# A change to a kernel

A Trainium2 kernel in raw Bass. Each change is traced through the code before it is run; then its result is given, and at the end why.

## The inputs

From the reference program:

~~~python
kernel_name = 'mk_sandwich_d1_jaxref_r8_b4273a'
_drawn_inputs = setup_inputs
def setup_inputs(seed: int=0):
    np.random.seed(seed)
    _w = jnp.asarray
    def _L0_attn_setup():
        import jax, jax.numpy as jnp
        import numpy as np
        B, S, D = (2, 256, 128)
        H = 16
        HD = D // H
        THETA = 1000.0
        SCALE = 0.02
        def _rope(t, cos, sin):
            even = t[..., ::2]
            odd = t[..., 1::2]
            return jnp.concatenate([even * cos - odd * sin, odd * cos + even * sin], axis=-1)
        key = jax.random.key(seed)
        k0, k1, k2, k3, k4 = jax.random.split(key, 5)
        x = jax.random.normal(k0, (B, S, D), dtype=jnp.float32)
        wq = SCALE * jax.random.normal(k1, (D, D), dtype=jnp.float32)
        wk = SCALE * jax.random.normal(k2, (D, HD), dtype=jnp.float32)
        wv = SCALE * jax.random.normal(k3, (D, HD), dtype=jnp.float32)
        wo = SCALE * jax.random.normal(k4, (D, D), dtype=jnp.float32)
        return {'x': x, 'wq': wq, 'wk': wk, 'wv': wv, 'wo': wo}
    _L0_attn_in = _L0_attn_setup()
    def _L0_ffn_setup():
        import jax, jax.numpy as jnp
        import numpy as np
        DIM = 128
        def _reference_tuple_inner(x, W_r, W_k, W_v, mu_r, mu_k):
            B, T, C = x.shape
            x_prev = jnp.concatenate([jnp.zeros((B, 1, C), x.dtype), x[:, :-1, :]], axis=1)
            xr = mu_r * x + (1.0 - mu_r) * x_prev
            xk = mu_k * x + (1.0 - mu_k) * x_prev
            r = jax.nn.sigmoid(jnp.einsum('btc,dc->btd', xr, W_r))
            k = jnp.einsum('btc,dc->btd', xk, W_k)
            k_act = jnp.square(jax.nn.relu(k))
            out = r * jnp.einsum('btc,dc->btd', k_act, W_v)
            new_state = x[:, -1, :]
            return (out, new_state)
        key = jax.random.key(seed)
        ks = jax.random.split(key, 6)
        B, T, C = (8, 256, DIM)
        x = jax.random.normal(ks[0], (B, T, C), dtype=jnp.float32)
        s = 1.0 / np.sqrt(C)
        W_r = jax.random.uniform(ks[1], (C, C), jnp.float32, -s, s)
        W_k = jax.random.uniform(ks[2], (C, C), jnp.float32, -s, s)
        W_v = jax.random.uniform(ks[3], (C, C), jnp.float32, -s, s)
        mu_r = jax.random.uniform(ks[4], (C,), jnp.float32)
        mu_k = jax.random.uniform(ks[5], (C,), jnp.float32)
        return {'x': x, 'W_r': W_r, 'W_k': W_k, 'W_v': W_v, 'mu_r': mu_r, 'mu_k': mu_k}
    _L0_ffn_in = _L0_ffn_setup()
    _d = {'L0_attn_x': _L0_attn_in['x'], 'L0_attn_wq': _L0_attn_in['wq'], 'L0_attn_wk': _L0_attn_in['wk'], 'L0_attn_wv': _L0_attn_in['wv'], 'L0_attn_wo': _L0_attn_in['wo'], 'L0_ffn_W_r': _L0_ffn_in['W_r'], 'L0_ffn_W_k': _L0_ffn_in['W_k'], 'L0_ffn_W_v': _L0_ffn_in['W_v'], 'L0_ffn_mu_r': _L0_ffn_in['mu_r'], 'L0_ffn_mu_k': _L0_ffn_in['mu_k']}
    _x0 = _d['L0_attn_x']
    _d['L0_attn_x'] = jax.random.normal(jax.random.fold_in(jax.random.key(seed), 1), (4, 1024, 128), dtype=_x0.dtype)
    del _x0
    return _d
def setup_inputs(seed=0):
    import zlib
    import numpy as np
    out = dict(_drawn_inputs(seed))
    spreads = {}
    factors = {}
    for name, (base, spread) in spreads.items():
        noise = np.random.default_rng([zlib.crc32(name.encode()), seed]).standard_normal(out[name].shape)
        drawn = base * np.exp(spread * noise) if base else spread * noise
        out[name] = jnp.asarray(drawn.astype(out[name].dtype))
    for name, factor in factors.items():
        out[name] = (out[name] * factor).astype(out[name].dtype)
    return out
~~~

## The kernel

This version passes the check below. Parts that the changes do not touch are left out, as marked.

~~~python
import itertools
from contextlib import ExitStack
import numpy as np
import concourse.bass as bass
from concourse import mybir
F32 = mybir.dt.float32
BF16 = mybir.dt.bfloat16
ALU = mybir.AluOpType
ACT = mybir.ActivationFunctionType
P = 128
B, S, D = 4, 1024, 128
H, HD = 16, 8
THETA = 1000.0
EPS = 1e-5
NT = S // P
HALF = S // 2
G = H // 4
SCALE = 1.0 / float(np.sqrt(HD))
NEG = -1e30
Q_PARTS = ((0, 0, 3), (3, 0, 2), (5, 0, 1))
K_PARTS = ((0, 3), (3, 2), (5, 1))
SIX = 6
KROWS = HD * SIX
ROWS = KROWS + 3
QT = 64
VW = 32
P_RING = 7
S_RING = 3
SIDE_PAIRS = 2
LN_SLOTS = 5
PV_COLS = 256
KV = 5 * HD
W_QA, W_QB, W_KV = 0, 128, 256
W_O, W_R, W_K, W_VF, W_MU = 296, 424, 552, 680, 808
W_COLS = 810
C_ID, C_EPS, C_COS, C_SIN, C_KCOS, C_KSIN = 0, 128, 129, 641, 1153, 1281
C_PICK = 1409
C_COLS = 1473
T_ID, T_ROW, T_MASK, T_Q = 0, 128, 256, 320
T_COLS = 704
BLOCKS = ((0, 4), (4, 8), (4, 6), (6, 8))
def width_of(q, kt):
    first, end = BLOCKS[q]
    return P * (end - max(first, kt))
def main_units(blocks):
    out = []
    for q in blocks:
        for kt in range(BLOCKS[q][1]):
            width = width_of(q, kt)
            if width <= HALF // 2:
                out += [(q, kt, a, 0, 2, width) for a in range(2)]
            else:
                out += [(q, kt, a, r, 1, width) for r in range(2) for a in range(2)]
    return out
GROUP_UNITS = len(main_units((0, 1)))
UNITS = main_units((0, 1)) + main_units((2, 3))
def max_jobs():
    out = []
    for t in range(S // QT):
        n = (t + 1) * QT
        out += [(t, k0, min(n, k0 + HALF)) for k0 in range(0, n, HALF)]
    return out
MAX_JOBS = max_jobs()
ACT_JOBS = ("unit", "kT", "q_sel", "xT", "mT", "y", "nT", "r", "k")
DVE_JOBS = ("max", "qab", "kv", "f", "o_sel")
def last_of_set(i):
    return i + 1 == len(UNITS) or UNITS[i + 1][:2] != UNITS[i][:2]
def first_of_set(i):
    return i == 0 or last_of_set(i - 1)
def set_end(i):
    while not last_of_set(i):
        i += 1
    return i
def on_diagonal(i):
    return UNITS[i][1] >= BLOCKS[UNITS[i][0]][0]
def place_in_set(i):
    at = 0
    while not first_of_set(i):
        i -= 1
        at += UNITS[i][4] * UNITS[i][5]
    return at
def heads_in_set(q, kt):
    return [2 * r + un[2] for un in UNITS if un[:2] == (q, kt) for r in range(un[3], un[3] + un[4])]
SECOND_HALF = [min(i for i, un in enumerate(UNITS) if un[0] == q) for q in (1, 2)]
MAX_END = (max(i for i, job in enumerate(MAX_JOBS) if job[0] * QT < HALF), len(MAX_JOBS) - 1)
LAST_PIECES = [(0, 4), (4, 6), (6, 8)]
LOAD_PARTS = ((0, 1), (1, G))
def pieces(b):
    return [(0, 4), (4, 8)] if b < B - 1 else LAST_PIECES
def pv_parts(q, kt):
    width = width_of(q, kt)
    return [(c, min(c + PV_COLS, width)) for c in range(0, width, PV_COLS)]
def last_pv(b, g, q):
    kt = BLOCKS[q][1] - 1
    return ("pv", b, g, q, kt, pv_parts(q, kt)[-1])
LAST = (B - 1, G - 1, 1)
LATE = 2
def by_parts(b):
    return range(1, len(pieces(b))) if b == B - 1 else range(0)
def blocks_of(b, g, h):
    return (2, 3) if (b, g, h) == LAST else (h,)
def half_of(b, p):
    return pieces(b)[p][0] // 4
def load_part(g):
    return int(g >= LOAD_PARTS[1][0])
POST_KINDS = ("o_norm", "o_mul", "o_sel", "y", "y_stats", "y_rstd", "y_norm", "x1", "x1_stats", "x1_rstd", "x1_norm",
              "nT", "diff", "mix_r", "mix_k", "r", "g_exp", "k", "g_ln", "sq", "g_sum", "g_out", "f", "f_stats", "f_rstd", "f_norm", "out")
PROJECTIONS = (("kv", ()), ("qab", (0,)), ("qab", (1,)))
MOVES = ("q_store", "q_load")
MIXES = ("mix_r", "mix_k")
POOL_LAST = (("f_norm", B - 1, 0), ("out", B - 1, 0))
EITHER = ("x_norm", "o_mul", "y_norm", "x1", "x1_norm", "diff", "mix_r", "mix_k", "g_sum", "sq", "f_norm", "out")
def on_dve(e):
    return e[0] in EITHER and (e[1] == 0 if e[0] == "x_norm" else e[1] == B - 1 and e not in POOL_LAST)
def on_act(e):
    return e[0].endswith("_rstd") and e[1] == (0 if e[0] == "x_rstd" else B - 1)
def PROJ_ORDER(b):
    return [("kv", b), ("qab", b, 0), ("qab", b, 1)]
def halves(b):
    late = LATE if b == B - 1 else G
    return ([(g, h) for g in range(late) for h in range(2)] + [(g, h) for h in range(2) for g in range(late, G)])
def streams(b):
    pv = []
    for g, h in halves(b):
        for q in blocks_of(b, g, h):
            pv += [("pv", b, g, q, kt, c) for kt in range(BLOCKS[q][1]) for c in pv_parts(q, kt)]
            pv.append(("o_copy", b, g, h) if q == h else ("o_part", b, q - 1))
    return {
        "x": [(kind, b, h) for kind in ("x_load", "x_stats", "x_rstd") for h in range(2)]
             + [(kind, b, h) for kind in ("x_norm", "xT") for h in range(2)]
             + list(PROJ_ORDER(b)) + [("prepare", 0)] * (b == 0),
        "k": [("k_split", b, i) for i in range(5)] + [("kT", b, h) for h in range(2)],
        "q sel": [("q_sel", b, h, i) for h in range(2) for i in range(2)] * (b == 0),
        "q": [[("q_split", b, r, i) for i in range(5)] for r in range(2)],
        "q move": [[("q_store", b, h)] + [("q_load", b, h, part) for part in range(b == 0, 2)] for h in range(2)],
        "xres": [("xres_load", b)],
        "max": [("max", b, g, i) for g, h in halves(b) for i in range(len(MAX_JOBS)) if MAX_JOBS[i][0] * QT // HALF == h],
        "close": [e for g, h in halves(b) for e in
                  [("m_join", b, g)] * h + [("m_split", b, g, h), ("mT", b, g, h), ("m_load", b, g, h)]],
        "main": [("unit", b, g, i) for g, h in halves(b) for i in range(len(UNITS))
                 if UNITS[i][0] in blocks_of(b, g, h)],
        "pv": pv,
        "post": [[(kind, b, p) for kind in POST_KINDS if kind != "o_sel" or p in by_parts(b)]
                 for p in range(len(pieces(b)))],
    }
def earlier_group(b, g, by):
    n = G * b + g - by
    return (n // G, n % G)
def later_pieces(b, p):
    return range(p, min(p + 2, len(pieces(b))))
def q_rows(b, g, h, i):
    return [("q_sel", b, h, i)] if b == g == 0 else [("q_load", b, h, load_part(g))]
def needs(e):
    kind, b = e[0], e[1]
    if kind == "unit":
# ... lines 156 to 160 left out
        _, _, g, q, kt, _ = e
# ... lines 162 to 164 left out
        _, _, g, qh = e
# ... lines 166 to 168 left out
        before = earlier_group(b, g, 2)
# ... lines 170 to 184 left out
    if kind == "q_split":
        _, _, r, i = e
        if i == 0:
            return [("qab", b, r), ("q_split", b - 1, r, 4)]
        return [("q_split", b, r, i - 1)] + [("q_store", b - 1, h) for h in range(2)] * (i == 1)
    if kind == "k_split":
        i = e[2]
        if i == 0:
            return [("kv", b), ("k_split", b - 1, 4)]
        return [("k_split", b, i - 1)] + [("kT", b - 1, 1)] * (i == 1)
    if kind == "q_load":
        _, _, h, part = e
        return [("q_store", b, h), ("unit", b - 2, LOAD_PARTS[part][1] - 1, GROUP_UNITS - 1)]
    if kind == "q_store":
        return [("q_split", b, r, 4) for r in range(2)] + [("q_load", b - 1, e[2], part) for part in range(b == 1, 2)]
    if kind == "q_sel":
        return [("q_split", b, r, 4) for r in range(2)]
    if kind == "kT":
        return [("k_split", b, 4), ("unit", b - 2, 3, GROUP_UNITS - 1)]
    own = e[1:]
    before = (b - 1, half_of(b, e[2])) if kind in POST_KINDS else None
    if kind in ("xT", "x_norm", "x_stats", "x_rstd"):
        before = (b - 1, e[2])
# ... lines 208 to 249 left out
def after(e):
    return {("qab", 0, 1): [("q_split", 0, 0, 0)], ("kT", 0, 0): [("q_split", 0, 1, 1)],
            ("kT", 0, 1): [("q_split", 0, 0, 3)], ("q_split", 0, 0, 2): [("q_split", 0, 1, 0)],
            ("q_sel", 0, 1, 0): [("max", 0, 0, 5)], ("x_stats", 1, 1): [("max", 0) + divmod(STATS1_AFTER, len(MAX_JOBS))],
            ("kv", 1): [("m_join", 0, 0)], ("qab", 1, 0): [("m_join", 0, 0)]}.get(e, [])
def steps(e):
    kind, b = e[0], e[1]
# ... lines 257 to 265 left out
        return [("pe", 20 + (k1 - k0) / 2.4 + own, 210), ("dve", 70 + 2 * (k1 - k0) / 0.96, 150)]
    if kind == "k_split":
        return [("pool", ((750, 900, 680, 880, 750) if b == 0 else (400, 550, 430, 550, 560))[e[2]], 80)]
    if kind == "q_sel":
        return [("pe", 660 if e[2] + e[3] else 300, 200), EVICT]
    if e == ("x_load", 0, 0) or e == ("x_load", 0, 1):
        return [("act", 100, 4000 + 300 * e[2])]
# ... lines 273 to 279 left out
    if kind in POST_KINDS:
        t0, t1 = pieces(b)[e[2]]
        share = (t1 - t0) / 4
    costs = DVE_STEPS[kind] if on_dve(e) else ACT_RSTD if on_act(e) else STEPS[kind]
    return [(engine, time * share, tail) for engine, time, tail in costs]
SP_ISSUE = 700
RSTD = [("pool", 1400, 90)]
ACT_RSTD = [("act", 700, 180)]
LN_STATS = [("dve", 1250, 150)]
LN_NORM = [("pool", 2400, 80)]
EVICT = ("act", 480, 180)
STEPS = {
    "x_rstd": RSTD, "y_rstd": RSTD, "x1_rstd": RSTD, "f_rstd": RSTD,
    "x_stats": LN_STATS, "y_stats": LN_STATS, "x1_stats": LN_STATS, "f_stats": LN_STATS,
    "x_norm": LN_NORM, "y_norm": LN_NORM, "x1_norm": LN_NORM, "f_norm": LN_NORM,
    "o_copy": [("act", 480, 180), ("sp", 4 * SP_ISSUE, 2300)],
    "o_part": [("act", 320, 180)], "o_sel": [("pe", 1750, 250), ("act", 1050, 200), ("dve", 620, 150)],
    "m_join": [("dve", 130, 150)], "m_split": [("pool", 1150, 80)],
    "mT": [("pe", 170, 200), ("act", 160, 180)], "m_load": [("sp", 2.4 * SP_ISSUE, 2300)],
    "x_load": [("act", 100, 3500)], "xres_load": [("sp", SP_ISSUE, 4500)],
    "xT": [("pe", 550, 250), EVICT], "nT": [("pe", 550, 250), EVICT],
    "y": [("pe", 900, 250), EVICT], "r": [("pe", 900, 250), ("act", 960, 180)],
    "diff": [("pool", 1050, 80)], "mix_r": [("pool", 2300, 80)], "mix_k": [("pool", 2300, 80)],
    "k": [("pe", 900, 250), EVICT], "f": [("pe", 900, 250), ("dve", 600, 150)],
    "g_exp": [EVICT], "g_ln": [EVICT], "g_sum": [("pool", 1270, 80)], "g_out": [EVICT],
    "kv": [("pe", 1800, 250), ("dve", 600, 150)], "kT": [("pe", 400, 200), EVICT], "qab": [("pe", 1800, 250), ("dve", 1200, 150)],
    "q_store": [("sp", 3 * SP_ISSUE, 3700)], "q_load": [("sp", 2 * SP_ISSUE, 4200)],
    "prepare": [("pool", 200, 200)],
    "o_norm": [("act", 1050, 200)], "o_mul": [("pool", 1270, 80)], "x1": [("pool", 1280, 80)],
    "sq": [("pool", 1150, 80)], "out": [("pool", 1280, 80), ("sp", SP_ISSUE, 2300)],
}
DVE_NORM = [("dve", 1000, 150)]
DVE_STEPS = {
# ... lines 313 to 316 left out
}
class Planner:
    def __init__(self):
        self.free = {n: 0.0 for n in ("pe", "act", "dve", "pool", "sp")}
        self.free["pe"] = float(PE_START)
        self.done = {}
        self.pair_free = [0.0] * SIDE_PAIRS
        self.slot_free = [0.0] * S_RING
        self.pairs = self.slots = 0
        self.units = self.sets = self.n_warm = 0
        self.set_free, self.out_free = [], 0.0
        self.stats = []
        self.mode = None
        self.beside_last, self.last_time = None, 0
    def ready(self, e):
# ... lines 332 to 337 left out
            t = max(t, self.done[n])
        if any(n not in self.done for n in after(e)):
            return None
        if e[0].endswith("_stats") and len(self.stats) >= LN_SLOTS:
            old = self.stats[-LN_SLOTS]
            norm = (old[0][:-6] + "_norm",) + old[1:]
            if norm not in self.done:
# ... lines 345 to 360 left out
    def beside(self, e, t):
        return e[0] == "unit" and self.beside_last not in (None, UNITS[e[3]][2]) and t <= self.free["pe"]
    def take(self, e):
# ... lines 364 to 386 left out
                self.out_free = t
        if e[0] == "pv" and e[5] == pv_parts(e[3], e[4])[-1]:
            self.set_free.append(t)
        if e[0] == "unit":
            self.units += 1
            self.sets += last_of_set(e[3])
        if e[0].endswith("_stats"):
            self.stats.append(e)
        self.done[e] = t
    def order(self, queues):
        out = []
        queues = {n: list(q) for n, q in queues.items()}
        while any(queues.values()):
            now = self.free["pe"]
            while True:
                waiting = []
                for rank, q in enumerate(queues.values()):
# ... lines 404 to 409 left out
                    if t is not None and t <= now + AHEAD[engine]:
                        waiting.append((max(t, self.free[engine]), rank, q))
                if not waiting:
                    break
# ... lines 414 to 440 left out
    def warm(self, gap):
        own_bank = not self.set_free or ("o_part", B - 1, len(LAST_PIECES) - 1) in self.done
        if not own_bank and (self.slots < S_RING or self.slot_free[self.slots % S_RING] > self.free["pe"] - SLOT_GAP):
            return None
        n, time = 0, 0.0
        while True:
            one = WARM if self.free["pe"] + time > COLD_END else 2 * WARM
            if time + one > gap - (WARM_GAP if own_bank else SLOT_GAP):
                return ("warm", self.n_warm, n, time, -1 if own_bank else self.slots) if n else None
            n, time = n + 1, time + one
# ... lines 451 to 472 left out
                c = -LATE_LEAD if e[1] == B - 1 and e[0] in POST_KINDS else -SMALL_LEAD
            cost[n] = c + WAIT * wait + SWITCH_COST * change
        return min(cost, key=cost.get)
DVE_LEAD, ACT_LEAD, PV_LEAD, PV_SETS, SMALL_LEAD, LATE_LEAD = 1200, 1500, -500, 100, 0, 0
WEIGHT = {"act": 0.3, "dve": 0.6}
WAIT = 3
EARLY = 200
AHEAD = {"act": 500, "dve": 0, "pool": 1000, "sp": 200}
ALONE = 100
BONUS, PV_BONUS = 2000.0, 0.0
SWITCH, SWITCH_COST = 105, 1
NEAR, FEED, PV_RANK, SMALL_RANK = 100, 500, 0, 350
X_GATE, X1_AFTER, STATS1_AFTER = -2, 16, 23
WARM, WARM_GAP, SLOT_GAP = 215, 300, 300
COLD_END, PE_START = 6500, 1400
def shape_of(e):
    return {"unit": 64, "max": 64, "pv": 32}.get(e[0], 128)
def gate(e):
    if e[0] in ("x_load", "x_stats", "x_rstd", "x_norm", "xT", "kv", "qab") and e[1] > 1:
        return int((G * (e[1] - 1) + X_GATE) * GROUP_UNITS)
    return 0
def timeline():
    parts = [streams(b) for b in range(B)]
    queues = {name: [e for part in parts for e in part[name]] for name in ("close", "pv", "main", "max")}
    for b in range(B):
        for name in ("q move", "q"):
            for n in range(2):
                queues[name, b, n] = parts[b][name][n]
        for name in ("k", "q sel", "x", "xres"):
            queues[name, b] = parts[b][name]
    for b in range(B):
        for p, post in list(enumerate(parts[b]["post"]))[::-1 if b == B - 1 else 1]:
# ... lines 505 to 507 left out
    def __init__(self):
        self.entries = timeline()
        self.n = {}
        count = {}
        for e in self.entries:
            for kind in self.kinds(e):
                self.n[kind, e] = count.get(kind, 0)
                count[kind] = count.get(kind, 0) + 1
# ... lines 516 to 534 left out
def layer(nc, x, weights, consts, selectors, out, q_rows_dram):
    plan = Counts()
    ctx = ExitStack()
    with ctx:
        def sb(name, shape, dt=F32):
            return ctx.enter_context(nc.sbuf_tensor(name, shape, dt))
        def pb(name, shape, dt=F32):
            return ctx.enter_context(nc.psum_tensor(name, shape, dt))
        def sem(name):
            return ctx.enter_context(nc.semaphore(name))
# ... lines 545 to 547 left out
        sel = sb("sel", [P, T_COLS], BF16)
# ... lines 549 to 557 left out
        q_parts = sb("q_parts", [P, 3, S], BF16)
        krot_a = sb("krot_a", [P, 2 * NT, HD])
        krot_b = sb("krot_b", [P, 2 * NT, HD])
        krot, krot_rest = krot_a, krot_b
        k_parts = sb("k_parts", [P, NT, P], BF16)
        warm_src = sb("warm_src", [P, HALF], BF16)
        qs = sb("qs", [P, 2, G, 2, 2 * HALF], BF16)
        k = sb("k", [P, 2, S], BF16)
        v = sb("v", [P, 2, NT, VW])
# ... lines 567 to 576 left out
        xres = sb("xres", [P, NT, D])
# ... lines 578 to 596 left out
        w_loaded, ident_loaded = sem("w_loaded"), sem("ident_loaded")
        tables_loaded, sel_loaded = sem("tables_loaded"), sem("sel_loaded")
        x_loaded, xres_loaded = [sem(f"x_loaded{h}") for h in range(2)], sem("xres_loaded")
        q_stored = [sem(f"q_stored{h}") for h in range(2)]
        q_loaded = [[sem(f"q_loaded{h}_{part}") for part in range(2)] for h in range(2)]
        m_loaded = [[sem(f"m_loaded{i}_{h}") for h in range(2)] for i in range(2)]
        o_moved = [sem(f"o_moved{i}") for i in range(2)]
        out_stored = [sem(f"out_stored{i}") for i in range(2)]
# ... lines 605 to 628 left out
        everything = plan.entries
        def upto(kind, e, each=1):
            return each * (plan.n[kind, e] + 1)
        def m_split_upto(half, step):
            return 4 * plan.n["m_split", ("m_split",) + half] + step
        def upto_either(e):
            name = "norm" if e[0].endswith("_norm") else e[0]
            return upto(name + (" on dve" if on_dve(e) else ""), e)
        def rstd_upto(e):
            return upto("rstd" + (" on act" if on_act(e) else ""), e)
        def attn_done(b, p):
            e = ("o_mul", b, p)
            return attn_ready[on_dve(e)], upto_either(e)
        def in_batch(e, per, n):
            return per * e[1] + n
        def walk(do):
            for e in everything:
                do(e)
        def stats_of(e):
            return e[0][:e[0].rindex("_")] + "_stats", e[1], e[2]
        def ln_slot(e):
            return plan.n["ln", stats_of(e)] % LN_SLOTS
        def ln_tiles(e):
            return 4 if e[0][:2] == "x_" else count(e)
        def norm_operands(e):
            h = e[2]
            if e[0] == "x_norm":
                return xin[:, 4 * h:4 * h + 4, :], xn[:, 4 * h:4 * h + 4, :]
            src, dst = {"y_norm": (y, z), "x1_norm": (x1, xn2), "f_norm": (ff, zf)}[e[0]]
            return tiles(src[:, cols(e)]), tiles(dst[:, cols(e)])
        def cols(e):
            t0, t1 = pieces(e[1])[e[2]]
            return slice(t0 * P, t1 * P)
        def moved_rows(e):
            return slice(0, P - 32 * (e[2] in by_parts(e[1])))
        def in_half(e):
            t0, t1 = pieces(e[1])[e[2]]
            return slice(t0 % 4 * P, (t0 % 4 + t1 - t0) * P)
        def count(e):
            t0, t1 = pieces(e[1])[e[2]]
            return t1 - t0
        def half_cols(h):
            return slice(h * HALF, (h + 1) * HALF)
        def tiles(ap):
            return ap.rearrange("p (t d) -> p t d", d=D)
        def before(e):
            return e[1] - 1, half_of(e[1], e[2])
        def slot_of(e, n=HALF):
            return score_ps[:, plan.n["slot", e] % S_RING, 0:n]
        def pair_of(e):
            return side_ps[:, plan.n["pair", e] % SIDE_PAIRS]
        def set_of(e):
            return plan.n["set", ("unit", e[1], e[2], set_end(e[3]))]
        all_sets = [e for e in everything if e[0] == "unit" and last_of_set(e[3])]
        after_last = min((e[1] for n, e in enumerate(everything) if e[0] == "warm"
                          and ("o_part", B - 1, len(LAST_PIECES) - 1) in everything[:n]), default=0)
        all_stats = [e for e in everything if e[0].endswith("_stats")]
        def split_step(engine, i, src_a, src_b, whole, rest, parts):
            if i == 0:
                return engine.tensor_tensor(out=whole, in0=src_a, in1=src_b, op=ALU.add)
            if i == 1:
                return engine.tensor_copy(parts[0], whole)
            if i == 2:
                return engine.tensor_tensor(out=rest, in0=whole, in1=parts[0], op=ALU.subtract)
            if i == 3:
                return engine.tensor_copy(parts[1], rest)
            return engine.tensor_tensor(out=parts[2], in0=rest, in1=parts[1], op=ALU.subtract)
        def by_tile(ap):
            return ap.rearrange("p (t q) -> p t q", q=QT)
        def q_split_of(r):
            parts = [q_parts[:, n, :].rearrange("p (t r q) -> p r t q", r=2, q=QT)[:, r] for n in range(3)]
            return tuple(by_tile(t[:, r, :]) for t in (rot_a, rot_b, rot, rot_rest)) + (parts,)
# ... lines 701 to 726 left out
        def divide_heads(engine, e):
            b, p = e[1:]
            rows = moved_rows(e)
            return engine.tensor_tensor(out=attn[rows, cols(e)], in0=att[rows, half_of(b, p), 0, in_half(e)],
                                        in1=recip[rows, cols(e)], op=ALU.mult)
        def add_residual(engine, e):
            t0, t1 = pieces(e[1])[e[2]]
            return engine.tensor_tensor(out=tiles(x1[:, cols(e)]), in0=tiles(z[:, cols(e)]), in1=xres[:, t0:t1, :],
                                        op=ALU.add)
        def token_shift(engine, e):
            return engine.tensor_tensor(out=shift[:, cols(e)], in0=xn2T[:, 0:S][:, cols(e)],
                                        in1=xn2T[:, 1:1 + S][:, cols(e)], op=ALU.subtract)
        def gate_sum(engine, e):
            return engine.tensor_tensor(out=gate_low[:, cols(e)], in0=gate_low[:, cols(e)], in1=gate_abs[:, cols(e)],
                                        op=ALU.add)
        def square(engine, e):
            return engine.tensor_tensor(out=k_act[:, cols(e)], in0=k_relu[:, cols(e)], in1=k_relu[:, cols(e)],
                                        op=ALU.mult)
        def add_ffn(engine, e):
            return engine.tensor_tensor(out=fin[:, cols(e)], in0=zf[:, cols(e)], in1=x1[:, cols(e)], op=ALU.add)
# ... lines 747 to 780 left out
                engine.wait_ge(slot_ready, upto("slot", ("nT",) + own))
                add_ffn(engine, e).then_inc(fin_ready[me], 1)
        def move(queue, e):
            kind, b = e[0], e[1]
            if kind == "q_store":
                h = e[2]
                for r in range(2):
                    queue.wait_ge(q_split_steps[r], 5 * b + 5)
                if b > 0:
                    for part in range(b == 1, 2):
                        queue.wait_ge(q_loaded[h][part], q_loads(b - 1, part))
                for row, part, n in Q_PARTS:
                    queue.dma_start(q_rows_dram[h, :, row:row + n, :],
                                    q_parts[64 * h:64 * h + 64, part:part + n, :]).then_inc(q_stored[h], 16)
            else:
                h, part = e[2:]
                g0, g1 = LOAD_PARTS[part]
                queue.wait_ge(q_stored[h], in_batch(e, 48, 48))
                if b >= 2:
                    queue.wait_ge(slot_ready, upto("slot", ("unit", b - 2, g1 - 1, GROUP_UNITS - 1)))
                for a in range(2):
                    rows = HD * G * a
                    queue.dma_start(qs[64 * a:64 * a + KROWS, b % 2, g0:g1, h, :],
                                    q_rows_dram[h, rows + HD * g0:rows + HD * g1]
                                    .rearrange("(g d) c s -> (d c) g s", d=HD)).then_inc(q_loaded[h][part], 16)
        def q_loads(b, part):
            return 32 * (b + (part > 0))
        block = ctx.enter_context(nc.Block())
        @block.sync
        def _(sp):
            sp.dma_start(xin[:, 0:4, :], x[0].rearrange("(t p) d -> p t d", p=P)[:, 0:4, :]).then_inc(x_loaded[0], 16)
            sp.dma_start(c[:, 0:C_COS], consts[:, 0:C_COS]).then_inc(ident_loaded, 16)
            sp.dma_start(w[:, :], weights[:, :]).then_inc(w_loaded, 16)
            sp.dma_start(c[:, C_COS:C_COLS], consts[:, C_COS:C_COLS]).then_inc(tables_loaded, 16)
            sp.dma_start(sel[:, :], selectors.bitcast(BF16)).then_inc(sel_loaded, 16)
            def do(e):
                kind = e[0]
                if kind == "xres_load":
                    b = e[1]
                    if b > 0:
                        sp.wait_ge(x1_ready[0], upto("x1", ("x1", b - 1, 0)))
                        sp.wait_ge(x1_ready[0], upto("x1", ("x1", b - 1, 1)))
                    sp.dma_start(xres[:, :, :], x[b].rearrange("(t p) d -> p t d", p=P)).then_inc(xres_loaded, 16)
                elif kind in MOVES:
                    move(sp, e)
                elif kind == "m_load":
                    _, b, g, h = e
                    sp.wait_ge(slot_done, upto("slot", ("mT", b, g, h)))
                    for a in range(2):
                        sp.dma_start(qs[64 * a + KROWS:64 * a + ROWS, b % 2, g, h, :],
                                     m_rows[24 * a:24 * a + 24, g % 2, h, :]).then_inc(m_loaded[g % 2][h], 16)
                elif kind == "o_copy":
                    _, b, g, qh = e
                    sp.wait_ge(o_copied, upto("o_copy", e))
                    if b > 0:
                        sp.wait_ge(*attn_done(b - 1, qh))
                    for j in range(4):
                        sp.dma_start(att[32 * g + HD * j:32 * g + HD * (j + 1), qh, :, :],
                                     o_out[32 * j:32 * j + 2 * HD, qh, :]).then_inc(o_moved[qh], 16)
                elif kind == "out":
                    _, b, p = e
                    sp.wait_ge(fin_ready[on_dve(e)], upto_either(e))
                    t0, t1 = pieces(b)[p]
                    sp.dma_start(out[b].rearrange("(t p) d -> p t d", p=P)[:, t0:t1, :],
                                 tiles(fin[:, cols(e)])).then_inc(out_stored[half_of(b, p)], 16)
            walk(do)
            for h in range(2):
                sp.wait_ge(out_stored[h], 16 * sum(half_of(b, p) == h for b in range(B) for p in range(len(pieces(b)))))
            for h in range(2):
                sp.wait_ge(q_stored[h], 48 * B)
        @block.tensor
        def _(pe):
            pe.wait_ge(warm_set, 1)
            def take_slot(e, n=HALF):
                if plan.n["slot", e] >= S_RING:
                    pe.wait_ge(slot_done, upto("slot", e) - S_RING)
                return slot_of(e, n)
            def take_pair(e):
                if plan.n["pair", e] >= SIDE_PAIRS:
                    pe.wait_ge(pair_done, upto("pair", e) - SIDE_PAIRS)
                return pair_of(e)
            def end_of(q):
                return P * (BLOCKS[q][1] - 4 * (q > 0))
            def queries(b, rows, g, q, r, n, width):
                return qs[rows, b % 2, g, int(q > 0), :].rearrange("p (t r q) -> p r t q", r=2, q=QT)[
                    :, r:r + n, (end_of(q) - width) // QT:end_of(q) // QT, :]
            def do(e):
# ... lines 868 to 879 left out
                elif kind == "pv":
# ... lines 881 to 888 left out
                    if kt == 0 and c0 == 0:
                        if q == BLOCKS.index(LAST_PIECES[2]):
                            pe.wait_ge(part_copied, 1)
                        elif (b, g, q) > (0, 0, 0):
                            pe.wait_ge(o_copied, 2 * G * b + halves(b).index((g, int(q > 0))))
                        if q == 0 and g == 0:
                            pe.wait_ge(pair_done, upto("pair", ("kv", b)))
# ... lines 896 to 902 left out
                elif kind == "max":
# ... lines 904 to 907 left out
                    if b == 0 and g == 0 and t % 4 == 0 and k0 == 0:
                        pe.wait_ge(slot_done, upto("slot", ("q_sel", 0, h, t % 8 // 4)))
                    elif i in (0, MAX_END[0] + 1):
                        pe.wait_ge(q_loaded[h][load_part(g)], q_loads(b, load_part(g)))
                    if g == 0 and i in (0, MAX_END[0] + 1):
                        pe.wait_ge(slot_done, upto("slot", ("kT", b, h)))
                    ps = take_pair(e)
# ... lines 915 to 940 left out
                elif kind == "warm":
                    _, index, n, _, slot = e
                    if index and index == after_last:
                        pe.wait_ge(part_copied, upto("o_part", ("o_part", B - 1, len(LAST_PIECES) - 1)))
                    if slot >= 0:
                        pe.wait_ge(slot_done, slot + 1 - S_RING)
                    bank = out_ps[:, :] if slot < 0 else score_ps[:, slot % S_RING, :]
                    for _ in range(n):
                        nc.tensor.matmul(bank, warm_src[:, 0:P], warm_src[:, :], start=True, stop=True)
                elif kind == "kv":
                    b = e[1]
                    ps = take_pair(e)
# ... lines 953 to 1032 left out
        def _(act):
            act.dma_start(xin[:, 4:8, :], x[0].rearrange("(t p) d -> p t d", p=P)[:, 4:8, :]).then_inc(x_loaded[1], 16)
            nc.scalar.preload_act_table_set("natural_log_exp_and_others")
            def do(e):
# ... lines 1037 to 1159 left out
                elif kind == "q_split" and e[3] in (1, 3):
                    _, b, r, i = e
                    act.wait_ge(q_split_steps[r], 5 * b + i)
                    if i == 1 and b > 0:
                        for h in range(2):
                            act.wait_ge(q_stored[h], in_batch(e, 48, 0))
                    _, _, whole, rest, parts = q_split_of(r)
                    nc.scalar.activation(parts[i // 2], whole if i == 1 else rest, ACT.Copy).then_inc(q_split_steps[r], 1)
            walk(do)
        @block.vector
# ... lines 1170 to 1361 left out
def rotary_order():
    half = HD // 2
    near = [2 * i for i in range(half)] + [2 * i + 1 for i in range(half)]
    far = [2 * i + 1 for i in range(half)] + [2 * i for i in range(half)]
    return near, far
def constant_array():
# ... lines 1368 to 1376 left out
    for n, (col, table) in enumerate(((C_KCOS, cos8), (C_KSIN, sin8))):
        by_token = np.tile(table.T.reshape(NT, P, 1, HD), (1, 1, 2, 1))
# ... lines 1379 to 1381 left out
    for h in range(2):
        cols = slice(h * HALF, (h + 1) * HALF)
        c[64 * h:64 * h + 64, C_COS:C_COS + HALF] = np.tile(cos8[:, cols], (2 * G, 1))
        c[64 * h:64 * h + 64, C_SIN:C_SIN + HALF] = np.tile(sin8[:, cols], (2 * G, 1))
    return c
def selector_array():
    t = np.zeros((P, T_COLS), np.float32)
    t[:, T_ID:T_ID + P] = np.eye(P)
    t[:, T_ROW:T_ROW + P] = np.tile(np.eye(QT), (2, 2))
    t[:, T_MASK:T_MASK + QT] = np.tile(np.where(np.arange(QT)[None, :] > np.arange(QT)[:, None], NEG, 0.0), (2, 1))
    for h, a, d in itertools.product(range(2), range(2), range(HD)):
        for row, part, n in Q_PARTS:
            for c in range(n):
                t[64 * h + 32 * a + d, T_Q + (part + c) * P + 64 * a + SIX * d + row + c] = 1.0
    bits = t.view(np.uint32)
    bits = (bits + 0x7FFF + ((bits >> 16) & 1)) >> 16
    return np.ascontiguousarray(bits.astype(np.uint16)).view(np.float32)
# ... lines 1399 to 1402 left out
        rows = [HD * (4 * g + 2 * r + a) + d for r in range(2) for a in range(2) for g in range(G) for d in order]
# ... lines 1404 to 1412 left out
def kernel(L0_attn_x, L0_attn_wq, L0_attn_wk, L0_attn_wv, L0_attn_wo, L0_ffn_W_r, L0_ffn_W_k,
# ... lines 1414 to 1425 left out
    ins = {n: nc.dram_tensor(n, v.shape, F32, kind="ExternalInput").ap() for n, v in arrays.items()}
    out = nc.dram_tensor("out", (B, S, D), F32, kind="ExternalOutput").ap()
    q_dram = nc.dram_tensor("q_rows_dram", (2, 2 * G * HD, SIX, S), BF16, kind="Internal").ap()
# ... lines 1429 to 1432 left out
~~~

## The check

Each version is built for the chip and then run in the instruction-level simulator with its race detector on. The run must end, and the outputs must be finite and agree with the reference within bounds. A version can fail by a data race, a semaphore race, a deadlock, NaN or inf, wrong values, a read of memory that it has not written, or a refusal by the build. The simulator fills memory that was never written with NaN and refuses most reads of bytes that still belong to an earlier tile. The race detector takes semaphore waits and drains, with what follows from them, as order. Queue order serves between TensorE's matmuls and transposes, except in the row-tile case below; on another engine it does not order a compute instruction's write after an earlier compute instruction's read, whatever the distance. It also counts as data races, when nothing orders them, two engines on one PSUM bank and 32-partition quadrant, reads included; two matmuls from different row tiles of one tiling mode into one bank and quadrant; and two Pool instructions in which different Q7 cores both read or both write the same 16 partitions, the cores being counted from each operand's start partition. A wait on an engine's compute instruction covers its earlier compute instructions. Most reads of SBUF or PSUM bytes last written under another tensor's name are refused, padding included.

## Change 1, to the kernel above

~~~diff
--- before.py
+++ after.py
@@ -27,7 +27,7 @@
 P_RING = 7
 S_RING = 3
 SIDE_PAIRS = 2
-LN_SLOTS = 5
+LN_SLOTS = 4
 PV_COLS = 256
 KV = 5 * HD
 W_QA, W_QB, W_KV = 0, 128, 256
@@ -94,7 +94,7 @@
     kt = BLOCKS[q][1] - 1
     return ("pv", b, g, q, kt, pv_parts(q, kt)[-1])
 LAST = (B - 1, G - 1, 1)
-LATE = 2
+LATE = 0
 def by_parts(b):
     return range(1, len(pieces(b))) if b == B - 1 else range(0)
 def blocks_of(b, g, h):
@@ -107,6 +107,8 @@
               "nT", "diff", "mix_r", "mix_k", "r", "g_exp", "k", "g_ln", "sq", "g_sum", "g_out", "f", "f_stats", "f_rstd", "f_norm", "out")
 PROJECTIONS = (("kv", ()), ("qab", (0,)), ("qab", (1,)))
 MOVES = ("q_store", "q_load")
+BULK = MOVES + ("xres_load",)
+BULK_DEPTH = 3
 MIXES = ("mix_r", "mix_k")
 POOL_LAST = (("f_norm", B - 1, 0), ("out", B - 1, 0))
 EITHER = ("x_norm", "o_mul", "y_norm", "x1", "x1_norm", "diff", "mix_r", "mix_k", "g_sum", "sq", "f_norm", "out")
@@ -132,7 +134,8 @@
         "k": [("k_split", b, i) for i in range(5)] + [("kT", b, h) for h in range(2)],
         "q sel": [("q_sel", b, h, i) for h in range(2) for i in range(2)] * (b == 0),
         "q": [[("q_split", b, r, i) for i in range(5)] for r in range(2)],
-        "q move": [[("q_store", b, h)] + [("q_load", b, h, part) for part in range(b == 0, 2)] for h in range(2)],
+        "q move": [("q_store", b, h, j) for h in range(2) for j in range(len(Q_PARTS))]
+                  + [("q_load", b, h, part, a) for part in range(b == 0, 2) for h in range(2) for a in range(2)],
         "xres": [("xres_load", b)],
         "max": [("max", b, g, i) for g, h in halves(b) for i in range(len(MAX_JOBS)) if MAX_JOBS[i][0] * QT // HALF == h],
         "close": [e for g, h in halves(b) for e in
@@ -149,7 +152,7 @@
 def later_pieces(b, p):
     return range(p, min(p + 2, len(pieces(b))))
 def q_rows(b, g, h, i):
-    return [("q_sel", b, h, i)] if b == g == 0 else [("q_load", b, h, load_part(g))]
+    return [("q_sel", b, h, i)] if b == g == 0 else [("q_load", b, h, load_part(g), a) for a in range(2)]
 def needs(e):
     kind, b = e[0], e[1]
     if kind == "unit":
@@ -186,17 +189,17 @@
         _, _, r, i = e
         if i == 0:
             return [("qab", b, r), ("q_split", b - 1, r, 4)]
-        return [("q_split", b, r, i - 1)] + [("q_store", b - 1, h) for h in range(2)] * (i == 1)
+        return [("q_split", b, r, i - 1)] + [("q_store", b - 1, 1, len(Q_PARTS) - 1)] * (i == 1)
     if kind == "k_split":
         i = e[2]
         if i == 0:
             return [("kv", b), ("k_split", b - 1, 4)]
         return [("k_split", b, i - 1)] + [("kT", b - 1, 1)] * (i == 1)
     if kind == "q_load":
-        _, _, h, part = e
-        return [("q_store", b, h), ("unit", b - 2, LOAD_PARTS[part][1] - 1, GROUP_UNITS - 1)]
+        _, _, h, part, _ = e
+        return [("q_store", b, h, len(Q_PARTS) - 1), ("unit", b - 2, LOAD_PARTS[part][1] - 1, GROUP_UNITS - 1)]
     if kind == "q_store":
-        return [("q_split", b, r, 4) for r in range(2)] + [("q_load", b - 1, e[2], part) for part in range(b == 1, 2)]
+        return [("q_split", b, r, 4) for r in range(2)] + [("q_load", b - 1, e[2], part, 1) for part in range(b == 1, 2)]
     if kind == "q_sel":
         return [("q_split", b, r, 4) for r in range(2)]
     if kind == "kT":
@@ -266,6 +269,13 @@
         return [("pe", 20 + (k1 - k0) / 2.4 + own, 210), ("dve", 70 + 2 * (k1 - k0) / 0.96, 150)]
     if kind == "k_split":
         return [("pool", ((750, 900, 680, 880, 750) if b == 0 else (400, 550, 430, 550, 560))[e[2]], 80)]
+    if kind in BULK:
+        kb = 512
+        if kind == "q_store":
+            kb = 128 * Q_PARTS[e[3]][2]
+        elif kind == "q_load":
+            kb = 96 * (LOAD_PARTS[e[3]][1] - LOAD_PARTS[e[3]][0])
+        return [("sp", SP_ISSUE, 0), ("dma", kb / DMA_RATE, 2000)]
     if kind == "q_sel":
         return [("pe", 660 if e[2] + e[3] else 300, 200), EVICT]
     if e == ("x_load", 0, 0) or e == ("x_load", 0, 1):
@@ -282,7 +292,7 @@
         share = (t1 - t0) / 4
     costs = DVE_STEPS[kind] if on_dve(e) else ACT_RSTD if on_act(e) else STEPS[kind]
     return [(engine, time * share, tail) for engine, time, tail in costs]
-SP_ISSUE = 700
+SP_ISSUE, DMA_RATE = 700, 0.25
 RSTD = [("pool", 1400, 90)]
 ACT_RSTD = [("act", 700, 180)]
 LN_STATS = [("dve", 1250, 150)]
@@ -292,18 +302,17 @@
     "x_rstd": RSTD, "y_rstd": RSTD, "x1_rstd": RSTD, "f_rstd": RSTD,
     "x_stats": LN_STATS, "y_stats": LN_STATS, "x1_stats": LN_STATS, "f_stats": LN_STATS,
     "x_norm": LN_NORM, "y_norm": LN_NORM, "x1_norm": LN_NORM, "f_norm": LN_NORM,
-    "o_copy": [("act", 480, 180), ("sp", 4 * SP_ISSUE, 2300)],
+    "o_copy": [("act", 480, 180), ("sp", 4 * SP_ISSUE, 0), ("dma", 150, 2000)],
     "o_part": [("act", 320, 180)], "o_sel": [("pe", 1750, 250), ("act", 1050, 200), ("dve", 620, 150)],
     "m_join": [("dve", 130, 150)], "m_split": [("pool", 1150, 80)],
-    "mT": [("pe", 170, 200), ("act", 160, 180)], "m_load": [("sp", 2.4 * SP_ISSUE, 2300)],
-    "x_load": [("act", 100, 3500)], "xres_load": [("sp", SP_ISSUE, 4500)],
+    "mT": [("pe", 170, 200), ("act", 160, 180)], "m_load": [("sp", 2.2 * SP_ISSUE, 0), ("dma", 50, 2000)],
+    "x_load": [("act", 100, 0), ("dma", 1000, 2000)],
     "xT": [("pe", 550, 250), EVICT], "nT": [("pe", 550, 250), EVICT],
     "y": [("pe", 900, 250), EVICT], "r": [("pe", 900, 250), ("act", 960, 180)],
     "diff": [("pool", 1050, 80)], "mix_r": [("pool", 2300, 80)], "mix_k": [("pool", 2300, 80)],
     "k": [("pe", 900, 250), EVICT], "f": [("pe", 900, 250), ("dve", 600, 150)],
     "g_exp": [EVICT], "g_ln": [EVICT], "g_sum": [("pool", 1270, 80)], "g_out": [EVICT],
     "kv": [("pe", 1800, 250), ("dve", 600, 150)], "kT": [("pe", 400, 200), EVICT], "qab": [("pe", 1800, 250), ("dve", 1200, 150)],
-    "q_store": [("sp", 3 * SP_ISSUE, 3700)], "q_load": [("sp", 2 * SP_ISSUE, 4200)],
     "prepare": [("pool", 200, 200)],
     "o_norm": [("act", 1050, 200)], "o_mul": [("pool", 1270, 80)], "x1": [("pool", 1280, 80)],
     "sq": [("pool", 1150, 80)], "out": [("pool", 1280, 80), ("sp", SP_ISSUE, 2300)],
@@ -317,7 +326,8 @@
 }
 class Planner:
     def __init__(self):
-        self.free = {n: 0.0 for n in ("pe", "act", "dve", "pool", "sp")}
+        self.free = {n: 0.0 for n in ("pe", "act", "dve", "pool", "sp", "dma")}
+        self.bulk = []
         self.free["pe"] = float(PE_START)
         self.done = {}
         self.pair_free = [0.0] * SIDE_PAIRS
@@ -338,6 +348,8 @@
             t = max(t, self.done[n])
         if any(n not in self.done for n in after(e)):
             return None
+        if e[0] in BULK and len(self.bulk) >= BULK_DEPTH:
+            t = max(t, self.bulk[-BULK_DEPTH])
         if e[0].endswith("_stats") and len(self.stats) >= LN_SLOTS:
             old = self.stats[-LN_SLOTS]
             norm = (old[0][:-6] + "_norm",) + old[1:]
@@ -387,6 +399,8 @@
                 self.out_free = t
         if e[0] == "pv" and e[5] == pv_parts(e[3], e[4])[-1]:
             self.set_free.append(t)
+        if e[0] in BULK:
+            self.bulk.append(t)
         if e[0] == "unit":
             self.units += 1
             self.sets += last_of_set(e[3])
@@ -473,17 +487,17 @@
                 c = -LATE_LEAD if e[1] == B - 1 and e[0] in POST_KINDS else -SMALL_LEAD
             cost[n] = c + WAIT * wait + SWITCH_COST * change
         return min(cost, key=cost.get)
-DVE_LEAD, ACT_LEAD, PV_LEAD, PV_SETS, SMALL_LEAD, LATE_LEAD = 1200, 1500, -500, 100, 0, 0
+DVE_LEAD, ACT_LEAD, PV_LEAD, PV_SETS, SMALL_LEAD, LATE_LEAD = 1200, 1500, -500, 100, 0, 1000
 WEIGHT = {"act": 0.3, "dve": 0.6}
 WAIT = 3
 EARLY = 200
-AHEAD = {"act": 500, "dve": 0, "pool": 1000, "sp": 200}
+AHEAD = {"act": 500, "dve": 0, "pool": 500, "sp": 200}
 ALONE = 100
 BONUS, PV_BONUS = 2000.0, 0.0
 SWITCH, SWITCH_COST = 105, 1
 NEAR, FEED, PV_RANK, SMALL_RANK = 100, 500, 0, 350
 X_GATE, X1_AFTER, STATS1_AFTER = -2, 16, 23
-WARM, WARM_GAP, SLOT_GAP = 215, 300, 300
+WARM, WARM_GAP, SLOT_GAP = 110, 100, 100
 COLD_END, PE_START = 6500, 1400
 def shape_of(e):
     return {"unit": 64, "max": 64, "pv": 32}.get(e[0], 128)
@@ -495,10 +509,9 @@
     parts = [streams(b) for b in range(B)]
     queues = {name: [e for part in parts for e in part[name]] for name in ("close", "pv", "main", "max")}
     for b in range(B):
-        for name in ("q move", "q"):
-            for n in range(2):
-                queues[name, b, n] = parts[b][name][n]
-        for name in ("k", "q sel", "x", "xres"):
+        for n in range(2):
+            queues["q", b, n] = parts[b]["q"][n]
+        for name in ("q move", "k", "q sel", "x", "xres"):
             queues[name, b] = parts[b][name]
     for b in range(B):
         for p, post in list(enumerate(parts[b]["post"]))[::-1 if b == B - 1 else 1]:
@@ -560,7 +573,7 @@
         krot_b = sb("krot_b", [P, 2 * NT, HD])
         krot, krot_rest = krot_a, krot_b
         k_parts = sb("k_parts", [P, NT, P], BF16)
-        warm_src = sb("warm_src", [P, HALF], BF16)
+        warm_src = sb("warm_src", [P, HALF // 2], BF16)
         qs = sb("qs", [P, 2, G, 2, 2 * HALF], BF16)
         k = sb("k", [P, 2, S], BF16)
         v = sb("v", [P, 2, NT, VW])
@@ -597,8 +610,8 @@
         w_loaded, ident_loaded = sem("w_loaded"), sem("ident_loaded")
         tables_loaded, sel_loaded = sem("tables_loaded"), sem("sel_loaded")
         x_loaded, xres_loaded = [sem(f"x_loaded{h}") for h in range(2)], sem("xres_loaded")
-        q_stored = [sem(f"q_stored{h}") for h in range(2)]
-        q_loaded = [[sem(f"q_loaded{h}_{part}") for part in range(2)] for h in range(2)]
+        q_stored = [[sem(f"q_stored{h}_{j}") for j in range(len(Q_PARTS))] for h in range(2)]
+        q_loaded = [[[sem(f"q_loaded{h}_{part}_{a}") for a in range(2)] for part in range(2)] for h in range(2)]
         m_loaded = [[sem(f"m_loaded{i}_{h}") for h in range(2)] for i in range(2)]
         o_moved = [sem(f"o_moved{i}") for i in range(2)]
         out_stored = [sem(f"out_stored{i}") for i in range(2)]
@@ -682,6 +695,7 @@
         all_sets = [e for e in everything if e[0] == "unit" and last_of_set(e[3])]
         after_last = min((e[1] for n, e in enumerate(everything) if e[0] == "warm"
                           and ("o_part", B - 1, len(LAST_PIECES) - 1) in everything[:n]), default=0)
+        bulk = [e for e in everything if e[0] in BULK]
         all_stats = [e for e in everything if e[0].endswith("_stats")]
         def split_step(engine, i, src_a, src_b, whole, rest, parts):
             if i == 0:
@@ -781,30 +795,36 @@
                 engine.wait_ge(slot_ready, upto("slot", ("nT",) + own))
                 add_ffn(engine, e).then_inc(fin_ready[me], 1)
         def move(queue, e):
-            kind, b = e[0], e[1]
+            kind, b, h = e[:3]
             if kind == "q_store":
-                h = e[2]
+                row, part, n = Q_PARTS[e[3]]
                 for r in range(2):
                     queue.wait_ge(q_split_steps[r], 5 * b + 5)
                 if b > 0:
-                    for part in range(b == 1, 2):
-                        queue.wait_ge(q_loaded[h][part], q_loads(b - 1, part))
-                for row, part, n in Q_PARTS:
-                    queue.dma_start(q_rows_dram[h, :, row:row + n, :],
-                                    q_parts[64 * h:64 * h + 64, part:part + n, :]).then_inc(q_stored[h], 16)
+                    for p in range(b == 1, 2):
+                        for a in range(2):
+                            queue.wait_ge(q_loaded[h][p][a], q_loads(b - 1, p))
+                queue.dma_start(q_rows_dram[h, :, row:row + n, :],
+                                q_parts[64 * h:64 * h + 64, part:part + n, :]).then_inc(q_stored[h][e[3]], 16)
             else:
-                h, part = e[2:]
+                part, a = e[3:]
                 g0, g1 = LOAD_PARTS[part]
-                queue.wait_ge(q_stored[h], in_batch(e, 48, 48))
+                for stored in q_stored[h]:
+                    queue.wait_ge(stored, in_batch(e, 16, 16))
                 if b >= 2:
                     queue.wait_ge(slot_ready, upto("slot", ("unit", b - 2, g1 - 1, GROUP_UNITS - 1)))
-                for a in range(2):
-                    rows = HD * G * a
-                    queue.dma_start(qs[64 * a:64 * a + KROWS, b % 2, g0:g1, h, :],
-                                    q_rows_dram[h, rows + HD * g0:rows + HD * g1]
-                                    .rearrange("(g d) c s -> (d c) g s", d=HD)).then_inc(q_loaded[h][part], 16)
+                rows = HD * G * a
+                queue.dma_start(qs[64 * a:64 * a + KROWS, b % 2, g0:g1, h, :],
+                                q_rows_dram[h, rows + HD * g0:rows + HD * g1]
+                                .rearrange("(g d) c s -> (d c) g s", d=HD)).then_inc(q_loaded[h][part][a], 16)
+        def bulk_done(e):
+            if e[0] == "q_store":
+                return q_stored[e[2]][e[3]], in_batch(e, 16, 16)
+            if e[0] == "q_load":
+                return q_loaded[e[2]][e[3]][e[4]], q_loads(e[1], e[3])
+            return xres_loaded, upto("xres_load", e, each=16)
         def q_loads(b, part):
-            return 32 * (b + (part > 0))
+            return 16 * (b + (part > 0))
         block = ctx.enter_context(nc.Block())
         @block.sync
         def _(sp):
@@ -815,6 +835,8 @@
             sp.dma_start(sel[:, :], selectors.bitcast(BF16)).then_inc(sel_loaded, 16)
             def do(e):
                 kind = e[0]
+                if kind in BULK and bulk.index(e) >= BULK_DEPTH:
+                    sp.wait_ge(*bulk_done(bulk[bulk.index(e) - BULK_DEPTH]))
                 if kind == "xres_load":
                     b = e[1]
                     if b > 0:
@@ -847,7 +869,8 @@
             for h in range(2):
                 sp.wait_ge(out_stored[h], 16 * sum(half_of(b, p) == h for b in range(B) for p in range(len(pieces(b)))))
             for h in range(2):
-                sp.wait_ge(q_stored[h], 48 * B)
+                for stored in q_stored[h]:
+                    sp.wait_ge(stored, 16 * B)
         @block.tensor
         def _(pe):
             pe.wait_ge(warm_set, 1)
@@ -908,7 +931,8 @@
                     if b == 0 and g == 0 and t % 4 == 0 and k0 == 0:
                         pe.wait_ge(slot_done, upto("slot", ("q_sel", 0, h, t % 8 // 4)))
                     elif i in (0, MAX_END[0] + 1):
-                        pe.wait_ge(q_loaded[h][load_part(g)], q_loads(b, load_part(g)))
+                        for a in range(2):
+                            pe.wait_ge(q_loaded[h][load_part(g)][a], q_loads(b, load_part(g)))
                     if g == 0 and i in (0, MAX_END[0] + 1):
                         pe.wait_ge(slot_done, upto("slot", ("kT", b, h)))
                     ps = take_pair(e)
@@ -946,7 +970,7 @@
                         pe.wait_ge(slot_done, slot + 1 - S_RING)
                     bank = out_ps[:, :] if slot < 0 else score_ps[:, slot % S_RING, :]
                     for _ in range(n):
-                        nc.tensor.matmul(bank, warm_src[:, 0:P], warm_src[:, :], start=True, stop=True)
+                        nc.tensor.matmul(bank[:, 0:HALF // 2], warm_src[:, 0:P], warm_src[:, :], start=True, stop=True)
                 elif kind == "kv":
                     b = e[1]
                     ps = take_pair(e)
@@ -1162,7 +1186,8 @@
                     act.wait_ge(q_split_steps[r], 5 * b + i)
                     if i == 1 and b > 0:
                         for h in range(2):
-                            act.wait_ge(q_stored[h], in_batch(e, 48, 0))
+                            for stored in q_stored[h]:
+                                act.wait_ge(stored, in_batch(e, 16, 0))
                     _, _, whole, rest, parts = q_split_of(r)
                     nc.scalar.activation(parts[i // 2], whole if i == 1 else rest, ACT.Copy).then_inc(q_split_steps[r], 1)
             walk(do)
~~~

### Trace

1. The diff, in order.
 - `LN_SLOTS` goes 5 to 4 (statistics ring). `LATE` goes 2 to 0 (the order of halves in batch 3).
 - `BULK` and `BULK_DEPTH = 3` are new.
 - "q move" becomes one queue of single-DMA events, `("q_store", b, h, j)` and `("q_load", b, h, part, a)`. `q_rows` and `needs` follow the new tuples.
 - `steps`, `STEPS` and `Planner` gain a "dma" resource and a `bulk` list.
 - `LATE_LEAD`, `AHEAD["pool"]`, `WARM`, `WARM_GAP` and `SLOT_GAP` change. `timeline` registers "q move" once per batch.
 - `warm_src` halves to 256 columns, and the warm matmul writes 256 columns.
 - `q_stored` becomes [h][j] and `q_loaded` becomes [h][part][a]. `move`, `bulk_done`, `q_loads`, the SP throttle, the SP tail, the PE wait in `max` and the ACT wait in `q_split` follow.

2. Store counts. Each `q_stored[h][j]` gets one DMA of 16 per batch. Loads wait `in_batch(e, 16, 16)` = 16b+16: 16 at b=0, 32 at b=1, 64 at b=3. The tail waits `16 * B` = 64, which is the final count. ACT waits `in_batch(e, 16, 0)` = 16b on all six before `q_split` step 1 of batch b, so 16 at b=1, when batch 0's stores are all in. Steps 2, 3 and 4 follow step 1 in the `q_split_steps[r]` chain, so `parts[1]` and `parts[2]` are not overwritten before the stores have read them.

3. Load counts. Part 0 is loaded for b=1,2,3, so each `q_loaded[h][0][a]` reaches 16, 32, 48. `q_loads(b, 0)` = 16b gives 16, 32, 48. Part 1 is loaded for b=0..3, reaching 16 to 64, and `q_loads(b, 1)` = 16(b+1) matches. The PE waits for both `a` at `i in (0, MAX_END[0] + 1)`. For b=0, g=0 the other branch is taken (t=0 and t=8, `k0 == 0`), so the missing part-0 load of batch 0 is never awaited. g=1 of batch 0 awaits part 1 at 16.

4. Can two increments of one of these semaphores be in flight together? The Trainium skill's DMA page warns that only the full 16 proves landing, and that two DMAs sharing a semaphore can fill each other's count. Store b+1 waits for `q_split_steps` at 5(b+1)+5, and step 1 of that split waited for store b. Load b+1 waits for stores b+1. Those waited for `q_loads(b, p)` on both `a`, with `range(b == 1, 2)` omitting only the part-0 load that batch 0 lacks. The increments are therefore serial, and splitting the semaphores makes every count stem from a single DMA.

5. DRAM contents. A store writes `q_rows_dram[h, :, row:row + n, :]` with (row, n) = (0,3), (3,2), (5,1): disjoint and covering all six. A load of h waits for all three `q_stored[h]`, so no row is unwritten. A store of h waits for all four (three other names at b=1: two `a` of part 1) load counts of that h. The missing h in that wait is harmless, because the DRAM is indexed by h.

6. Destination in `qs`. Load a writes partitions 64a to 64a+47 of slot `b % 2`. From b=2 it waits for the slot of `("unit", b - 2, g1 - 1, GROUP_UNITS - 1)`, as before for each a. Only batches 0 and 1 are named there; both keep group-major order, since `late` = G for b < 3. The changed `LATE` does not invalidate it.

7. Throttle. At bulk position n ≥ 3, SP waits on `bulk_done(bulk[n-3])`. Batch 0's first wait is before `("q_store",0,1,0)` if no xres load is interleaved, on `q_stored[0][0] >= 16`. A middle case, `("q_load",2,0,0,0)`, yields `q_loaded[0][0][0] >= 32`, its own count. The last kind is `xres_loaded` at 16(n+1). The awaited DMA was issued earlier in the same walk, so does it form a cycle? No: a DMA already issued finishes without SP. Seven or more bulk events separate two xres loads, so no later xres increment can meet that wait. Whether `kinds` numbers "xres_load" is in left-out lines.

8. Planner names. `q_split` needs only `("q_store", b-1, 1, 2)`. The queue emits stores h0 j0..2, h1 j0..2 in order, so that is the last. `q_load` needs j=2 of its h, and `q_store` needs a=1 of each prior part, emitted after a=0. References to batch −1 existed before and are filtered, if at all, in left-out `ready`. BULK costs start with "sp", which is in `AHEAD`, and "dma" is in `self.free`. The deleted `STEPS` entries for `q_store`, `q_load` and `xres_load` are preceded by the `kind in BULK` return.

9. `LATE = 0`. `halves(3)` was (0,0),(0,1),(1,0),(1,1),(2,0),(3,0),(2,1),(3,1). It is now (0..3, 0), then (0..3, 1). The new situation is (2,0) running before (0,1), with rings such as `m_rows[.., g % 2, h, :]` reused. Does h=0 of group 2 touch h=1 of group 0? The printed index includes h, `m_loaded[g % 2][h]` is per half, and `m_split_upto(half, step)` takes a half. Per h the groups still run 0,1,2,3. The `max` needs and the DVE writes of the maxima are left out, so a whole-group dependency cannot be excluded there.

10. Other users of that order. The PV wait is `2 * G * b + halves(b).index(...)`: 24 for (0,0), 28 for (0,1), 31 for (3,1), derived from the new order. `o_out[.., qh, :]` and `o_moved[qh]` are per half, with increasing g. The wait for `kT` h=1 sits at g=0, i=MAX_END[0]+1, and no h=0 job reads keys past 512 (`k0` runs below n ≤ 512). The first h=1 half is still g=0. `LAST` = (3,3,1) is still final, so `part_copied` keeps its meaning.

11. `LN_SLOTS = 4`. `ln_slot` and `ready` both use the constant: stats number n requires the norm of n−4. Five outstanding stats would block the order. x stats come in pairs, and each post chain runs stats, rstd, norm before its next stats. At the start, x(0,0), x(0,1), x(1,0), x(1,1) fill four, and the fifth stats needs `x_norm` (0,0), long done by then. No cycle shows; the runtime wait in `norm_stats` is left out.

12. Warm matmuls. Moving operand 128×256 bf16, stationary `warm_src[:, 0:P]`, output 256 fp32 columns in one bank: legal. On `score_ps` the wait `slot + 1 - S_RING` frees the slot first. On `out_ps`, `own_bank` holds while `set_free` is empty, which includes the time between the two PV chunks of set (0,0), (0,256) and (256,512). Smaller gaps could let a warm batch in there and clobber chunk one. Each unit of that set has the full width 512 (`width <= HALF // 2` is false), so both chunks become ready with the same units and no idle gap lies between them. After the last `o_part` the PE waits on `part_copied` at the first such batch, found by `after_last`.

13. `warm_src` falls by 512 bytes per partition. Eight semaphores are added (6−2 and 8−4).

14. Weighing. The printed counts agree everywhere, and every new wait looks back to a DMA already issued. The riskiest new access is batch 3's group 2 first half reusing ring slots before group 0's second half. The lines that close it, as far as printed, are the per-half indices `m_rows[24 * a:24 * a + 24, g % 2, h, :]` and `m_loaded[g % 2][h]`. The remaining danger is a whole-group dependency in left-out lines, which would show as a stuck order or a race. The forecast is a pass.

Verdict before the run: it passes the check (chance of passing: 77 in 100).

### Result

The version passed the check.

## Why change 1 passed

A near version failed with a semaphore race:

~~~text
SemaphoreRace: SP (I-68) waits for semaphore $107 q_stored0 >= 16, which can be met by SP (I-59) (incremented it to 16) and also by SP (I-65) (incremented it to 48): on hardware the wait may pass after either.
~~~

From that version to this one (the hunks that bear on the fault; 3 others are left out):

~~~diff
--- before.py
+++ after.py
@@ -611,6 +611,6 @@
         tables_loaded, sel_loaded = sem("tables_loaded"), sem("sel_loaded")
         x_loaded, xres_loaded = [sem(f"x_loaded{h}") for h in range(2)], sem("xres_loaded")
-        q_stored = [sem(f"q_stored{h}") for h in range(2)]
-        q_loaded = [[sem(f"q_loaded{h}_{part}") for part in range(2)] for h in range(2)]
+        q_stored = [[sem(f"q_stored{h}_{j}") for j in range(len(Q_PARTS))] for h in range(2)]
+        q_loaded = [[[sem(f"q_loaded{h}_{part}_{a}") for a in range(2)] for part in range(2)] for h in range(2)]
         m_loaded = [[sem(f"m_loaded{i}_{h}") for h in range(2)] for i in range(2)]
         o_moved = [sem(f"o_moved{i}") for i in range(2)]
@@ -803,11 +803,13 @@
                 if b > 0:
                     for p in range(b == 1, 2):
-                        queue.wait_ge(q_loaded[h][p], q_loads(b - 1, p))
+                        for a in range(2):
+                            queue.wait_ge(q_loaded[h][p][a], q_loads(b - 1, p))
                 queue.dma_start(q_rows_dram[h, :, row:row + n, :],
-                                q_parts[64 * h:64 * h + 64, part:part + n, :]).then_inc(q_stored[h], 16)
+                                q_parts[64 * h:64 * h + 64, part:part + n, :]).then_inc(q_stored[h][e[3]], 16)
             else:
                 part, a = e[3:]
                 g0, g1 = LOAD_PARTS[part]
-                queue.wait_ge(q_stored[h], in_batch(e, 48, 48))
+                for stored in q_stored[h]:
+                    queue.wait_ge(stored, in_batch(e, 16, 16))
                 if b >= 2:
                     queue.wait_ge(slot_ready, upto("slot", ("unit", b - 2, g1 - 1, GROUP_UNITS - 1)))
@@ -815,13 +817,13 @@
                 queue.dma_start(qs[64 * a:64 * a + KROWS, b % 2, g0:g1, h, :],
                                 q_rows_dram[h, rows + HD * g0:rows + HD * g1]
-                                .rearrange("(g d) c s -> (d c) g s", d=HD)).then_inc(q_loaded[h][part], 16)
+                                .rearrange("(g d) c s -> (d c) g s", d=HD)).then_inc(q_loaded[h][part][a], 16)
         def bulk_done(e):
             if e[0] == "q_store":
-                return q_stored[e[2]], in_batch(e, 48, 16 * (e[3] + 1))
+                return q_stored[e[2]][e[3]], in_batch(e, 16, 16)
             if e[0] == "q_load":
-                return q_loaded[e[2]][e[3]], q_loads(e[1], e[3]) - 16 * (1 - e[4])
+                return q_loaded[e[2]][e[3]][e[4]], q_loads(e[1], e[3])
             return xres_loaded, upto("xres_load", e, each=16)
         def q_loads(b, part):
-            return 32 * (b + (part > 0))
+            return 16 * (b + (part > 0))
         block = ctx.enter_context(nc.Block())
         @block.sync
@@ -868,5 +870,6 @@
                 sp.wait_ge(out_stored[h], 16 * sum(half_of(b, p) == h for b in range(B) for p in range(len(pieces(b)))))
             for h in range(2):
-                sp.wait_ge(q_stored[h], 48 * B)
+                for stored in q_stored[h]:
+                    sp.wait_ge(stored, 16 * B)
         @block.tensor
         def _(pe):
@@ -929,5 +932,6 @@
                         pe.wait_ge(slot_done, upto("slot", ("q_sel", 0, h, t % 8 // 4)))
                     elif i in (0, MAX_END[0] + 1):
-                        pe.wait_ge(q_loaded[h][load_part(g)], q_loads(b, load_part(g)))
+                        for a in range(2):
+                            pe.wait_ge(q_loaded[h][load_part(g)][a], q_loads(b, load_part(g)))
                     if g == 0 and i in (0, MAX_END[0] + 1):
                         pe.wait_ge(slot_done, upto("slot", ("kT", b, h)))
@@ -1183,5 +1187,6 @@
                     if i == 1 and b > 0:
                         for h in range(2):
-                            act.wait_ge(q_stored[h], in_batch(e, 48, 0))
+                            for stored in q_stored[h]:
+                                act.wait_ge(stored, in_batch(e, 16, 0))
                     _, _, whole, rest, parts = q_split_of(r)
                     nc.scalar.activation(parts[i // 2], whole if i == 1 else rest, ACT.Copy).then_inc(q_split_steps[r], 1)
~~~

The riskiest addition is the SP throttle. `BULK_DEPTH = 3` makes SP wait for one chosen DMA while later ones are in flight.

In the near version all three stores of a half incremented `q_stored[h]`. `bulk_done` waited for `in_batch(e, 48, 16 * (e[3] + 1))`, which is 16 for the first store of batch 0. The message reports this wait, `q_stored0 >= 16`, as one that I-59 (to 16) and I-65 (to 48) can both meet. These are likely the first and third stores, since the ids are not tied to events in print. The rule comes from the message. The DMA page of the Trainium skill agrees: DMAs in flight on one semaphore can fill each other's count.

Here `.then_inc(q_stored[h][e[3]], 16)` and `.then_inc(q_loaded[h][part][a], 16)` give each DMA of a batch its own semaphore. `bulk_done` returns the same one, at 16(b+1) for a store and `q_loads` for a load.

Reuse in the next batch is serial. A load waits for all three stores of its half. The next batch's store waits for both `a` of every prior load of that half, and the split before it waits for all six stores. The waits in `max`, in ACT's `q_split` and at SP's tail cover every new semaphore. The passing kernel before the change also shared a semaphore, but it waited only at whole-batch counts such as 48.

On a chip. No chip run of this version is shown, and a pass in the simulator leaves that open.

The trace in hindsight. The cause was right. Step 4 decided it: one DMA per semaphore, with batches kept in series, and step 7 applied that to the throttle.

Step 5 is false in "three other names at b=1: two `a` of part 1". With `range(b == 1, 2)` a store at b=1 makes two waits, not three.

Step 7's "Seven or more bulk events separate two xres loads" was a guess, as the emitted order depends on left-out lines. The printed `x1_ready` waits are the firmer ground. Step 12's "no idle gap" was also a guess. Steps 9 and 11 leaned on left-out lines.

For the checker, the pass settles the doubts on `LATE = 0`, the four statistics slots and the warm matmuls. It does not show which unseen lines protect them.

To carry over. When a change adds a wait for one DMA among several in flight, check that no other DMA in flight increments that semaphore, and that its next reuse is ordered behind the present wait or behind this DMA's completion. A count that is safe for the whole batch need not be safe for a part of it.
